# A change to a kernel

A Trainium2 kernel in raw Bass. Each change is traced through the code before it is run; then its result is given, and at the end why.

## The inputs

From the reference program:

~~~python
kernel_name = 'mk_macaron_d1_jaxref_r4_484ca6'
~~~

The reference program's inputs, by name, type and shape:

~~~text
L0_attn_x: float32 [32, 512, 256]
L0_attn_Wq: float32 [256, 256]
L0_attn_Wk: float32 [256, 256]
L0_attn_Wv: float32 [256, 256]
L0_attn_Wf: float32 [256, 256]
L0_attn_g_norm_w: float32 [64]
L0_attn_Wo: float32 [256, 256]
L0_ffn_m1: float32 [256, 64]
L0_ffn_m2: float32 [64, 16, 64]
L0_ffn_mb: float32 [16, 64]
L0_ffn_w1: float32 [256, 16, 64]
L0_ffn_w2: float32 [64, 16, 256]
L0_ffn_b2: float32 [256]
~~~

## The kernel

This version passes the check below. Parts that the changes do not touch are left out, as marked.

~~~python
from contextlib import ExitStack
import concourse.bass as bass
from concourse import mybir
P = 128
class Tile:
    def __init__(self, n0, base, tiles, i=None, unroll=2):
        self.n = n0 if i is None else i * unroll + n0
        self.row = self.n - base
        self.slot = n0 % 2
        self.half = n0 // 2 if i is None else i * (unroll // 2) + n0 // 2
        self.ring = n0 % 4
        self.chunk = (n0 - base) % 4
        self.seq = (n0 - base) // 4 if i is None else i * (unroll // 4) + (n0 - base) // 4
        self.last = base + tiles
    def has(self, lag):
        return not isinstance(self.n, int) or 0 <= self.n - lag < self.last
def after(eng, sem, tile, lag=0):
    if tile.has(lag):
        eng.wait_ge(sem, tile.n + (1 - lag))
def after_dma(eng, sems, tile, lag=0):
    if tile.has(lag):
        eng.wait_ge(sems[tile.slot], tile.half * 16 + 16 * (1 - lag // 2))
def pipeline(eng, stages, tiles, base, unroll, longest_lag):
    low = min(o for _, o in stages)
    high = max(o for _, o in stages)
    def step(s, i=None):
        for stage, offset in stages:
            if i is not None or 0 <= s + offset < tiles:
                stage(Tile(base + s + offset, base, tiles, i, unroll))
    start = -(-(longest_lag - low) // unroll) * unroll
    trips = max((tiles - high - start) // unroll, 0)
    for s in range(-high, start):
        step(s)
    if trips:
        with eng.Fori(0, trips) as i:
            for s in range(unroll):
                step(start + s, i)
    for s in range(start + trips * unroll, tiles - low):
        step(s)
def build(nc, a, out, tiles, d_model, d_ff, d2, d_low, heads):
    f32, f16 = mybir.dt.float32, mybir.dt.float16
    ALU = mybir.AluOpType
    ACT = mybir.ActivationFunctionType
    AX = mybir.AxisListType
    KD = d_model // P
    KF = d_ff // P
    GROUPS = d_ff // d2
    BANK = 512
    EPS = 1e-5
    S_LOW = 64.0
    S_UP = 64.0
    S_DOWN = 16.0
    FFN_SCALE = 0.5 / (S_UP * S_DOWN)
    FLOOR = -3.0e38
    S_ATT = 64.0
    HD = d_model // heads
    PAIRS = d_model // P
    CHUNKS = 4
    GATE = 1.0 / 8.0
    QK_SCALE = float(HD) ** -0.5
    MIDDLE = P // 2
    ctx = ExitStack()
    with ctx:
        def sb(name, shape, dt=f32):
            return ctx.enter_context(nc.sbuf_tensor(name, shape, dt))
        def sem(name):
            return ctx.enter_context(nc.semaphore(name))
        def pair(name):
            return [sem(f"{name}0"), sem(f"{name}1")]
        def psum(scope, name, cols, dt=f32):
            return scope.enter_context(nc.psum_tensor(name, [P, cols], dt))
        ident16 = sb("ident16", [P, P], f16)
        w1_hl = sb("w1_hl", [P, 2, KD, d_ff], f16)
        w2_hl = sb("w2_hl", [P, 2, KF, d_model], f16)
        m1_hl = sb("m1_hl", [P, 2, KD, P], f16)
        m2_high2 = sb("m2_high2", [P, d_ff], f16)
# ... lines 77 to 93 left out
        stats = sb("stats", [P, 2, 6])
        moments = sb("moments", [P, 2, 2])
        var_eps = sb("var_eps", [P, 2, 1])
        rstd = sb("rstd", [P, 2, 1])
        xc = sb("xc", [P, 2, d_model])
        xn_hl = sb("xn_hl", [P, 2, 2, d_model], f16)
        xT_hl = sb("xT_hl", [P, 2, 2, KD, P], f16)
        step = sb("step", [P, 2, GROUPS, d2 + 2], f16)
        low_h1 = sb("low_h1", [P, 2, P], f16)
        names = ["w1", "w2", "m1", "m2", "mb"]
        loaded = {n: sem(f"loaded_{n}") for n in names + ["b2", "wqkfv", "wo", "g"]}
        mb_rows_placed = sem("mb_rows_placed")
        ident_zeroed, ident_made = sem("ident_zeroed"), sem("ident_made")
        consts_set = sem("consts_set")
        highs_made, lows_made = sem("highs_made"), sem("lows_made")
        mb_chain = sem("mb_chain")
        masks_zeroed, masks_made, wo_scaled = sem("masks_zeroed"), sem("masks_made"), sem("wo_scaled")
        with ExitStack() as staging:
            def st(name, shape, dt=f32):
                return staging.enter_context(nc.sbuf_tensor(name, shape, dt))
# ... lines 114 to 126 left out
            with nc.Block() as block:
                @block.sync
                def _(sp):
                    sp.dma_start(m1_f[:, :, 0:d_low],
                                 a["m1"].rearrange("(k p) l -> p k l", p=P)).then_inc(loaded["m1"], 16)
                    sp.dma_start(m1_f[:, :, d_low:P],
                                 a["m1"].rearrange("(k p) l -> p k l", p=P)).then_inc(loaded["m1"], 16)
                    for h in range(2):
                        sp.dma_start(m2_f[h * d_low:(h + 1) * d_low, :],
                                     a["m2"].rearrange("l x y -> l (x y)")).then_inc(loaded["m2"], 16)
                    sp.dma_start(mb_f[:, :], a["mb"].rearrange("(a x) y -> a (x y)", a=1)).then_inc(loaded["mb"], 16)
                    sp.dma_start(w1_f[:, :, :],
                                 a["w1"].rearrange("(k p) x y -> p k (x y)", p=P)).then_inc(loaded["w1"], 16)
                    for h in range(2):
                        sp.dma_start(w2_f[h * d2:(h + 1) * d2, :, :],
                                     a["w2"].rearrange("y (c h) d -> h y c d", h=2)[h]).then_inc(loaded["w2"], 16)
                    sp.dma_start(b2_f[:, :], a["b2"].rearrange("(a d) -> a d", a=1).broadcast_to([P, d_model])
                                 ).then_inc(loaded["b2"], 16)
                    for n, w in enumerate(("Wq", "Wk", "Wf", "Wv")):
                        sp.dma_start(wqkfv_f[:, :, n], a[w].rearrange("(k p) d -> p k d", p=P)
                                     ).then_inc(loaded["wqkfv"], 16)
                    sp.dma_start(wo_f[:, :, :], a["Wo"].rearrange("(k p) d -> p k d", p=P)).then_inc(loaded["wo"], 16)
                    for h in range(P // HD):
                        sp.dma_start(g_f[h * HD:(h + 1) * HD, :], a["g"].rearrange("(v a) -> v a", a=1)
                                     ).then_inc(loaded["g"], 16)
                    sp.wait_ge(mb_chain, 5)
                    sp.wait_ge(consts_set, 1)
                    sp.dma_start(m2_low_mb[d_low:d_low + 3, :], mb_parts[0:1, :, :]).then_inc(mb_rows_placed, 16)
                    sp.wait_ge(mb_rows_placed, 16)
                @block.gpsimd
                def _(pool):
                    nc.gpsimd.memset(ident16[:, :], 0.0).then_inc(ident_zeroed, 1)
                    pool.wait_ge(ident_zeroed, 1)
                    nc.gpsimd.affine_select(out=ident16[:, :], in_=ident16[:, :], compare_op=ALU.not_equal,
                                            fill=1.0, base=0, pattern=[[-1, P]],
                                            channel_multiplier=1).then_inc(ident_made, 1)
                    nc.gpsimd.memset(minus_half[:, :], -0.5)
                    nc.gpsimd.memset(eps_col[:, :], EPS)
                    nc.gpsimd.memset(eps_sum_col[:, :], EPS * HD)
                    nc.gpsimd.memset(restart[:, :], 0.0).then_inc(ident_zeroed, 1)
                    pool.wait_ge(ident_zeroed, 2)
                    nc.gpsimd.memset(restart[:, 0:d_ff:d2], FLOOR).then_inc(ident_made, 1)
                    nc.gpsimd.memset(ident32[:, :], 0.0).then_inc(masks_zeroed, 1)
                    pool.wait_ge(masks_zeroed, 1)
                    nc.gpsimd.affine_select(out=ident32[:, :], in_=ident32[:, :], compare_op=ALU.not_equal,
                                            fill=1.0, base=0, pattern=[[-1, P]],
                                            channel_multiplier=1).then_inc(masks_made, 1)
                    nc.gpsimd.memset(causal[:, :], 1.0).then_inc(masks_zeroed, 1)
                    pool.wait_ge(masks_zeroed, 2)
                    nc.gpsimd.affine_select(out=causal[:, :], in_=causal[:, :], compare_op=ALU.is_ge,
                                            fill=0.0, base=0, pattern=[[1, P]],
                                            channel_multiplier=-1).then_inc(masks_made, 1)
                    nc.gpsimd.memset(half_f[:, :], 1.0).then_inc(masks_zeroed, 1)
                    pool.wait_ge(masks_zeroed, 3)
                    nc.gpsimd.affine_select(out=half_f[:, :], in_=half_f[:, :], compare_op=ALU.is_ge,
                                            fill=0.0, base=MIDDLE - 1, pattern=[[0, P]],
                                            channel_multiplier=-1).then_inc(masks_made, 1)
                    pool.wait_ge(masks_made, 3)
                    nc.gpsimd.tensor_scalar(early16[:, :], half_f[:, :], GATE, None, ALU.mult)
                    nc.gpsimd.tensor_scalar(late16[:, :], half_f[:, :], -GATE, GATE, ALU.mult, ALU.add)
                    nc.gpsimd.tensor_tensor(tri_f[:, :], causal[:, :], half_f[:, :],
                                            ALU.subtract).then_inc(masks_made, 1)
                    pool.wait_ge(masks_made, 4)
                    nc.gpsimd.tensor_scalar(ramp16[:, :], tri_f[:, :], GATE, None, ALU.mult)
                    nc.gpsimd.memset(own_head[:, :], 0.0).then_inc(masks_zeroed, 1)
                    pool.wait_ge(masks_zeroed, 4)
                    for h in range(P // HD):
                        nc.gpsimd.memset(own_head[h * HD:(h + 1) * HD, h * HD:(h + 1) * HD], 1.0
                                         ).then_inc(masks_made, 1)
                @block.scalar
                def _(act):
                    nc.scalar.preload_act_table_set("natural_log_exp_and_others")
                    act.wait_ge(loaded["m1"], 32)
                    nc.scalar.activation(m1_hl[:, 0], m1_f[:, :, :], ACT.Copy, scale=S_LOW).then_inc(highs_made, 1)
                    act.wait_ge(loaded["m2"], 32)
                    nc.scalar.activation(m2_high2[:, :], m2_f[:, :], ACT.Copy, scale=S_LOW).then_inc(highs_made, 1)
                    act.wait_ge(loaded["w1"], 16)
                    nc.scalar.activation(w1_hl[:, 0], w1_f[:, :, :], ACT.Copy, scale=S_UP).then_inc(highs_made, 1)
                    act.wait_ge(loaded["w2"], 32)
                    nc.scalar.activation(w2_hl[:, 0], w2_f[:, :, :], ACT.Copy, scale=S_DOWN).then_inc(highs_made, 1)
                    act.wait_ge(loaded["b2"], 16)
                    nc.scalar.activation(half_b2[:, :], b2_f[:, :], ACT.Copy, scale=0.5).then_inc(highs_made, 1)
                    act.wait_ge(loaded["wqkfv"], 64)
                    nc.scalar.activation(wqkfv_hl[:, 0], wqkfv_f[:, :, :, :].rearrange("p k n d -> p k (n d)"),
                                         ACT.Copy, scale=S_ATT).then_inc(highs_made, 1)
                    act.wait_ge(wo_scaled, 1)
                    nc.scalar.activation(wo_hl[:, 0], wo_f[:, :, :], ACT.Copy, scale=S_ATT).then_inc(highs_made, 1)
                @block.vector
                def _(dve):
                    nc.vector.memset(step[:, :, :, :], 0.0)
                    nc.vector.memset(m2_low_mb[d_low:P, :], 0.0).then_inc(consts_set, 1)
                    nc.vector.memset(low_h1[d_low:P, :, :], S_LOW)
                    dve.wait_ge(loaded["mb"], 16)
                    nc.vector.tensor_scalar(mb_parts[:, 0], mb_f[:, :], S_LOW, None, ALU.mult).then_inc(mb_chain, 1)
                    dve.wait_ge(mb_chain, 1)
                    nc.vector.scalar_tensor_tensor(mb_rest[:, 0], mb_f[:, :], S_LOW, mb_parts[:, 0],
                                                   ALU.mult, ALU.subtract).then_inc(mb_chain, 1)
                    dve.wait_ge(mb_chain, 2)
                    nc.vector.tensor_copy(mb_parts[:, 1], mb_rest[:, 0]).then_inc(mb_chain, 1)
                    dve.wait_ge(mb_chain, 3)
                    nc.vector.tensor_sub(mb_rest[:, 1], mb_rest[:, 0], mb_parts[:, 1]).then_inc(mb_chain, 1)
                    dve.wait_ge(mb_chain, 4)
                    nc.vector.tensor_copy(mb_parts[:, 2], mb_rest[:, 1]).then_inc(mb_chain, 1)
                    dve.wait_ge(highs_made, 1)
                    nc.vector.scalar_tensor_tensor(m1_hl[:, 1], m1_f[:, :, :], S_LOW, m1_hl[:, 0],
                                                   ALU.mult, ALU.subtract)
                    dve.wait_ge(highs_made, 2)
                    nc.vector.scalar_tensor_tensor(m2_low_mb[0:d_low, :], m2_f[0:d_low, :], S_LOW,
                                                   m2_high2[0:d_low, :], ALU.mult, ALU.subtract)
                    dve.wait_ge(highs_made, 3)
                    nc.vector.scalar_tensor_tensor(w1_hl[:, 1], w1_f[:, :, :], S_UP, w1_hl[:, 0],
                                                   ALU.mult, ALU.subtract)
                    dve.wait_ge(highs_made, 4)
                    nc.vector.scalar_tensor_tensor(w2_hl[:, 1], w2_f[:, :, :], S_DOWN, w2_hl[:, 0],
                                                   ALU.mult, ALU.subtract)
                    dve.wait_ge(highs_made, 6)
                    nc.vector.scalar_tensor_tensor(wqkfv_hl[:, 1],
                                                   wqkfv_f[:, :, :, :].rearrange("p k n d -> p k (n d)"), S_ATT,
                                                   wqkfv_hl[:, 0], ALU.mult, ALU.subtract)
                    dve.wait_ge(loaded["wo"], 16)
                    dve.wait_ge(loaded["g"], 32)
                    nc.vector.tensor_scalar(wo_f[:, :, :], wo_f[:, :, :], g_f[:, :], None,
                                            ALU.mult).then_inc(wo_scaled, 1)
                    dve.wait_ge(highs_made, 7)
                    nc.vector.scalar_tensor_tensor(wo_hl[:, 1], wo_f[:, :, :], S_ATT, wo_hl[:, 0],
                                                   ALU.mult, ALU.subtract)
        class Norm:
# ... lines 254 to 260 left out
            def load(self, sp, t, src_t):
                after(sp, self.centred, t, lag=2)
                sp.dma_start(x_in[:, t.slot], src_t[t.row]).then_inc(self.loaded[t.slot], 16)
            def stats(self, dve, t):
                after(dve, self.centred, t, lag=2)
                after(dve, self.var_eps_made, t, lag=2)
                after_dma(dve, self.loaded, t)
                nc.vector.bn_stats(stats[:, t.slot], x_in[:, t.slot]).then_inc(self.stats_made, 1)
            def aggregate(self, dve, t):
                if isinstance(t.n, int):
                    after(dve, self.stats_made, t)
                nc.vector.bn_aggr(moments[:, t.slot], stats[:, t.slot]).then_inc(self.moments_made, 1)
            def centre(self, pool, t):
                after(pool, self.moments_made, t)
                nc.gpsimd.tensor_tensor(var_eps[:, t.slot], moments[:, t.slot, 1:2], eps_col[:, 0:1],
                                        ALU.add).then_inc(self.var_eps_made, 1)
                after(pool, self.var_eps_made, t)
                after(pool, self.low_made, t, lag=2)
                nc.gpsimd.tensor_tensor(rstd[:, t.slot], var_eps[:, t.slot], minus_half[:, 0:1],
                                        ALU.pow).then_inc(self.rstd_made, 1)
                nc.gpsimd.tensor_tensor(xc[:, t.slot], x_in[:, t.slot],
                                        moments[:, t.slot, 0:1].broadcast_to([P, d_model]), ALU.subtract).then_inc(self.centred, 1)
            def high(self, act, t):
                after(act, self.rstd_made, t)
                after(act, self.centred, t)
                after(act, self.xT_done, t, lag=2)
                nc.scalar.activation(xn_hl[:, t.slot, 0], xc[:, t.slot], ACT.Copy,
                                     scale=rstd[:, t.slot]).then_inc(self.high_made, 1)
            def low(self, dve, t):
                after(dve, self.high_made, t)
                nc.vector.scalar_tensor_tensor(xn_hl[:, t.slot, 1], xc[:, t.slot], rstd[:, t.slot],
                                               xn_hl[:, t.slot, 0], ALU.mult,
                                               ALU.subtract).then_inc(self.low_made, 1)
            def transpose(self, pe, t, xT_ps):
                after(pe, self.low_made, t)
                after(pe, self.xT_made, t, lag=1)
                for part in range(2):
                    for k in range(KD):
                        at = (part * KD + k) * P
                        last = nc.tensor.transpose(xT_ps[:, at:at + P],
                                                   xn_hl[:, t.slot, part, k * P:(k + 1) * P], ident16[:, :])
                last.then_inc(self.xT_done, 1)
            def evacuate(self, act, t, xT_ps):
                after(act, self.xT_done, t)
                nc.scalar.activation(xT_hl[:, t.slot], xT_ps, ACT.Copy).then_inc(self.xT_made, 1)
        def three(dst, left, right, blocks):
            last = None
            for k in range(blocks):
                for lp, rp in ((0, 0), (0, 1), (1, 0)):
                    last = nc.tensor.matmul(dst, left(lp, k), right(rp, k), start=(k == 0 and lp == rp),
                                            stop=(k == blocks - 1 and lp == 1))
            return last
        def ffn_phase(src, dst, base):
            src_t = src.rearrange("(t p) d -> t p d", p=P)
            dst_t = dst.rearrange("(t p) d -> t p d", p=P)
            UNROLL, LONGEST_LAG = 8, 2
            scope = ExitStack()
            def fb(name, shape, dt=f32):
                return scope.enter_context(nc.sbuf_tensor(f"{name}_{base}", shape, dt))
            logits_ps = psum(scope, f"logits_ps_{base}", 2 * BANK)
            mid_ps = psum(scope, f"mid_ps_{base}", 2 * BANK)
            hotT_ps = psum(scope, f"hotT_ps_{base}", 2 * BANK, f16)
            front_ps = psum(scope, f"front_ps_{base}", BANK)
            res_ps = psum(scope, f"res_ps_{base}", BANK)
            xT_ps = front_ps[:, 0:BANK // 2].bitcast(f16)
            low_ps = front_ps[:, BANK // 2:BANK // 2 + P]
            low_hl = fb("low_hl", [P, 2, P], f16)
            runmax = fb("runmax", [P, d_ff])
            onehot = fb("onehot", [P, 2, d_ff], f16)
            hotT = fb("hotT", [P, 2, KF, P], f16)
            midT_hl = fb("midT_hl", [P, 2, 2, KF, P], f16)
            with nc.Block() as block:
                @block.sync
                def _(sp):
                    def load_residual(t):
                        after(sp, out_made, t, lag=2)
                        sp.dma_start(x_res[:, t.slot], src_t[t.row]).then_inc(res_loaded[t.slot], 16)
                    def store(t):
                        after(sp, out_made, t)
                        sp.dma_start(dst_t[t.row], x_out[:, t.slot]).then_inc(out_stored[t.slot], 16)
                    pipeline(sp, [(lambda t: norm.load(sp, t, src_t), 4), (load_residual, 0), (store, -1)], tiles, base, UNROLL, LONGEST_LAG)
                    for s in range(2):
                        sp.wait_ge(out_stored[s], 16 * (base + tiles) // 2)
                @block.gpsimd
                def _(pool):
                    def add_bias(t):
                        after_dma(pool, res_loaded, t)
                        nc.gpsimd.tensor_tensor(x_res[:, t.slot], x_res[:, t.slot], half_b2[:, :],
                                                ALU.add).then_inc(res_biased, 1)
                    pipeline(pool, [(lambda t: norm.centre(pool, t), 3), (add_bias, -1)],
                             tiles, base, UNROLL, LONGEST_LAG)
                @block.scalar
                def _(act):
                    def evacuate_hot(t):
                        after(act, hotT_done, t)
                        after(act, masked, t, lag=2)
                        nc.scalar.activation(hotT[:, t.slot], hotT_ps[:, :], ACT.Copy).then_inc(hotT_made, 1)
                    def mid_high(t):
                        after(act, mid_done, t)
                        after(act, res_done, t, lag=2)
                        nc.scalar.activation(midT_hl[:, t.slot, 0], mid_ps[:, :], ACT.Relu).then_inc(mid_high_made, 1)
                    def low_high(t):
                        after(act, low_done, t)
                        after(act, logits_done, t, lag=2)
                        nc.scalar.activation(low_hl[:, t.slot], low_ps, ACT.Copy).then_inc(low_high_made, 1)
                        nc.scalar.activation(low_h1[0:d_low, t.slot], low_ps[0:d_low, :],
                                             ACT.Copy).then_inc(low_h1_made, 1)
                    def evacuate_xT(t):
                        after(act, mid_done, t, lag=2)
                        norm.evacuate(act, t, xT_ps)
                    pipeline(act, [(mid_high, 0), (low_high, 1), (lambda t: norm.high(act, t), 3),
                                   (evacuate_hot, 0), (evacuate_xT, 2)],
                             tiles, base, UNROLL, LONGEST_LAG)
                @block.vector
                def _(dve):
                    def first_max(t):
                        after(dve, logits_done, t)
                        nc.vector.tensor_tensor_scan(runmax[:, :], restart[:, :], logits_ps[:, :], FLOOR,
                                                     ALU.add, ALU.max).then_inc(runmax_made, 1)
                        after(dve, runmax_made, t)
                        groups = runmax[:, :].rearrange("p (g d) -> p g d", g=GROUPS)
                        nc.vector.tensor_tensor(step[:, t.slot, :, 1:d2 + 1], groups,
                                                groups[:, :, d2 - 1:d2].broadcast_to([P, GROUPS, d2]),
                                                ALU.is_equal).then_inc(step_made, 1)
                    def pick(t):
                        after(dve, step_made, t)
                        after(dve, hotT_done, t, lag=2)
                        nc.vector.tensor_tensor(
                            onehot[:, t.slot].rearrange("p (g d) -> p g d", g=GROUPS),
                            step[:, t.slot, :, 1:d2 + 1], step[:, t.slot, :, 0:d2],
                            ALU.subtract).then_inc(onehot_made, 1)
                    def mid_low(t):
                        after(dve, mid_high_made, t)
                        nc.vector.scalar_tensor_tensor(midT_hl[:, t.slot, 1], mid_ps[:, :], 0.0,
                                                       midT_hl[:, t.slot, 0], ALU.max,
                                                       ALU.subtract).then_inc(mid_low_made, 1)
                    def low_low(t):
                        after(dve, low_high_made, t)
                        nc.vector.tensor_tensor(low_hl[d_low:P, t.slot], low_ps[d_low:P, :],
                                                low_hl[d_low:P, t.slot], ALU.subtract).then_inc(low_low_made, 1)
                    def mask(t):
                        after(dve, mid_low_made, t)
                        after(dve, hotT_made, t)
                        nc.vector.tensor_tensor(midT_hl[:, t.slot], midT_hl[:, t.slot],
                                                hotT[:, t.slot:t.slot + 1].broadcast_to([P, 2, KF, P]),
                                                ALU.mult).then_inc(masked, 1)
                    def finish(t):
                        after(dve, res_done, t)
                        after(dve, res_biased, t)
                        after_dma(dve, out_stored, t, lag=2)
                        nc.vector.scalar_tensor_tensor(x_out[:, t.slot],
                                                       res_ps[:, 0:d_model], FFN_SCALE,
                                                       x_res[:, t.slot], ALU.mult, ALU.add).then_inc(out_made, 1)
                    pipeline(dve, [(lambda t: norm.stats(dve, t), 3), (mask, -1), (first_max, 0),
                                   (lambda t: norm.aggregate(dve, t), 3), (pick, 0), (low_low, 1), (mid_low, 0),
                                   (finish, -1), (lambda t: norm.low(dve, t), 3)],
                             tiles, base, UNROLL, LONGEST_LAG)
                @block.tensor
                def _(pe):
                    def mask_logits(t):
                        after(pe, low_low_made, t)
                        after(pe, low_h1_made, t)
                        after(pe, runmax_made, t, lag=1)
                        for c in range(2):
                            cols = slice(c * BANK, (c + 1) * BANK)
                            nc.tensor.matmul(logits_ps[:, cols], low_hl[:, t.slot], m2_high2[:, cols],
                                             start=True, stop=False)
                            last = nc.tensor.matmul(logits_ps[:, cols], low_h1[:, t.slot], m2_low_mb[:, cols],
                                                    start=False, stop=True)
                        last.then_inc(logits_done, 1)
                    def transpose_hot(t):
                        after(pe, onehot_made, t)
                        after(pe, hotT_made, t, lag=1)
                        for c in range(KF):
                            last = nc.tensor.transpose(hotT_ps[:, c * P:(c + 1) * P],
                                                       onehot[:, t.slot, c * P:(c + 1) * P], ident16[:, :])
                        last.then_inc(hotT_done, 1)
                    def up(t):
                        after(pe, mid_high_made, t, lag=1)
                        after(pe, mid_low_made, t, lag=1)
                        for c in range(KF):
                            cols = slice(c * P, (c + 1) * P)
                            last = three(mid_ps[:, cols], lambda p, k: w1_hl[:, p, k, cols],
                                         lambda p, k: xT_hl[:, t.slot, p, k], KD)
                        last.then_inc(mid_done, 1)
                    def low_rank(t):
                        after(pe, norm.xT_made, t)
                        after(pe, low_low_made, t, lag=1)
                        after(pe, low_h1_made, t, lag=1)
                        three(low_ps, lambda p, k: m1_hl[:, p, k], lambda p, k: xT_hl[:, t.slot, p, k],
                              KD).then_inc(low_done, 1)
                    def down(t):
                        after(pe, masked, t)
                        after(pe, out_made, t, lag=1)
                        three(res_ps[:, 0:d_model],
                              lambda p, k: midT_hl[:, t.slot, p, k], lambda p, k: w2_hl[:, p, k],
                              KF).then_inc(res_done, 1)
                    def transpose_x(t):
                        after(pe, low_h1_made, t, lag=1)
                        after(pe, low_low_made, t, lag=1)
                        norm.transpose(pe, t, xT_ps)
                    pipeline(pe, [(mask_logits, 0), (up, 0), (low_rank, 1), (down, -1), (transpose_hot, 0),
                                  (transpose_x, 2)],
                             tiles, base, UNROLL, LONGEST_LAG)
            scope.close()
        def attention_phase(src, dst):
# ... lines 467 to 469 left out
            D = d_model
            scope = ExitStack()
            def fb(name, shape, dt=f32):
                return scope.enter_context(nc.sbuf_tensor(name, shape, dt))
# ... lines 474 to 523 left out
            S = {n: sem(n) for n in (
# ... lines 525 to 536 left out
            def heads_of(ap):
                return ap.rearrange("p (h m) -> p h m", h=heads)
            def pairs_of(ap):
                return ap.rearrange("p (a c) -> p a c", a=PAIRS)
            def per_head(ap):
                return ap.rearrange("p (h a) -> p h a", a=1).broadcast_to([P, heads, HD])
# ... lines 543 to 547 left out
            LATER = range(1, CHUNKS)
            EARLIER = range(0, CHUNKS - 1)
            with nc.Block() as block:
                @block.sync
                def _(sp):
                    def load_residual(t):
                        after(sp, S["att_res_added"], t, lag=2)
                        sp.dma_start(x_res[:, t.slot], src_t[t.row]).then_inc(res_loaded[t.slot], 16)
                    def store(t):
                        after(sp, S["att_res_added"], t)
                        sp.dma_start(dst_t[t.row], x_out[:, t.slot]).then_inc(out_stored[t.slot], 16)
                    pipeline(sp, [(lambda t: norm.load(sp, t, src_t), 4), (store, -2), (load_residual, -1)],
                             tiles, base, UNROLL, LONGEST_LAG)
                    for s in range(2):
                        sp.wait_ge(out_stored[s], 16 * tiles // 2)
                @block.gpsimd
                def _(pool):
                    def gate_low(t):
                        after(pool, S["gate_high"], t)
                        nc.gpsimd.tensor_tensor(gate_hl[:, t.slot, 1], logsig[:, t.slot, 2], gate_hl[:, t.slot, 0],
                                                ALU.subtract).then_inc(S["gate_low"], 1)
                    def swish(t):
                        after(pool, S["sig_made"], t)
                        after(pool, S["o_done"], t, lag=4)
                        nc.gpsimd.tensor_tensor(qk[:, t.ring], qkfv[:, t.ring, 0:2], sig[:, t.slot],
                                                ALU.mult).then_inc(S["qk_made"], 1)
                    def own_decay(t):
                        if t.chunk:
                            after_chunk(pool, S["decay_rows_made"], t, LATER)
                            after(pool, S["L_done"], t, lag=2)
                            nc.gpsimd.tensor_tensor(
                                pairs_of(decay_own[:, t.slot]), pairs_of(decay_rows[:, t.slot]),
                                own_head[:, :].rearrange("p (a c) -> p a c", a=1).broadcast_to([P, PAIRS, P]),
                                ALU.mult).then_inc(S["decay_own_made"], 1)
                    def weight(t):
                        after(pool, S["prob_made"], t)
                        after(pool, S["PtT_done"], t, lag=2)
                        nc.gpsimd.tensor_tensor(Pt[:, t.slot], prob[:, t.slot], expG[:, t.ring],
                                                ALU.mult).then_inc(S["Pt_made"], 1)
                    def rms(t):
                        after(pool, S["o_sum_made"], t)
                        nc.gpsimd.tensor_tensor(o_sum_eps[:, t.slot], o_sum[:, t.slot],
                                                eps_sum_col[:, :].broadcast_to([P, heads]),
                                                ALU.add).then_inc(S["o_sum_eps_made"], 1)
                        after(pool, S["o_sum_eps_made"], t)
                        nc.gpsimd.tensor_tensor(o_rms[:, t.slot], o_sum_eps[:, t.slot],
                                                minus_half[:, :].broadcast_to([P, heads]),
                                                ALU.pow).then_inc(S["o_rms_made"], 1)
                        after(pool, S["o_rms_made"], t)
                        after(pool, S["o_low_made"], t, lag=2)
                        nc.gpsimd.tensor_tensor(heads_of(o_norm[:, t.slot]), heads_of(o_raw[:, t.slot]),
                                                per_head(o_rms[:, t.slot]), ALU.mult).then_inc(S["o_norm_made"], 1)
                    pipeline(pool, [(rms, -2), (gate_low, 1), (lambda t: norm.centre(pool, t), 3), (swish, 1),
                                    (weight, 0), (own_decay, 1)],
                             tiles, base, UNROLL, LONGEST_LAG)
# ... lines 603 to 690 left out
                    def evacuate_xT(t):
                        after(act, S["qk_done"], t, lag=2)
                        norm.evacuate(act, t, xT_ps)
# ... lines 694 to 732 left out
                    def mask_B(t):
                        after(dve, S["o_done"], t, lag=1)
                        mask_heads(B_masked, t, S["B_done"], S["B_made"])
# ... lines 736 to 816 left out
                    def finish(t):
                        after(dve, S["proj_done"], t)
                        after_dma(dve, res_loaded, t)
                        after_dma(dve, out_stored, t, lag=2)
                        nc.vector.scalar_tensor_tensor(x_out[:, t.slot], bank_qk[:, 0:D], HD ** 0.5 / S_ATT,
                                                       x_res[:, t.slot], ALU.mult, ALU.add
                                                       ).then_inc(S["att_res_added"], 1)
# ... lines 824 to 830 left out
                @block.tensor
                def _(pe):
                    def project(dst, t, first, last):
                        return three(dst, lambda p, k: xT_hl[:, t.slot, p, k],
                                     lambda p, k: wqkfv_hl[:, p, k, first * D:last * D], KD)
                    def transpose_Pt(t):
                        after(pe, S["Pt_made"], t)
                        after(pe, S["StT_made"], t, lag=-1)
                        for a in range(PAIRS):
                            last = nc.tensor.transpose(bank_sT[:, a * P:(a + 1) * P], Pt[:, t.slot, a * P:(a + 1) * P],
                                                       ident32[:, :])
                        last.then_inc(S["PtT_done"], 1)
# ... lines 843 to 970 left out
        norm = Norm("ffn")
        res_loaded, out_stored = pair("res_loaded"), pair("out_stored")
        low_done, low_high_made = sem("low_done"), sem("low_high_made")
        low_h1_made, low_low_made = sem("low_h1_made"), sem("low_low_made")
        logits_done, runmax_made, step_made = sem("logits_done"), sem("runmax_made"), sem("step_made")
        onehot_made, mid_done = sem("onehot_made"), sem("mid_done")
        mid_high_made, mid_low_made, masked = sem("mid_high_made"), sem("mid_low_made"), sem("masked")
        hotT_done, hotT_made = sem("hotT_done"), sem("hotT_made")
        res_done, res_biased, out_made = sem("res_done"), sem("res_biased"), sem("out_made")
        x1 = nc.dram_tensor("x1", [tiles * P, d_model], f32, kind="Internal").ap()
        x2 = nc.dram_tensor("x2", [tiles * P, d_model], f32, kind="Internal").ap()
# ... lines 982 to 984 left out
INPUTS = {
# ... lines 986 to 989 left out
def kernel(**inputs):
# ... lines 991 to 996 left out
    for short, name in INPUTS.items():
# ... lines 998 to 1002 left out
        a[short] = nc.dram_tensor(f"in_{name}", arr.shape, _mybir.dt.from_np(arr.dtype), kind="ExternalInput").ap()
    tokens, d_model = arrays["in_L0_attn_x"].shape
    d_low, groups, d2 = arrays["in_L0_ffn_m2"].shape
    heads = d_model // arrays["in_L0_attn_g_norm_w"].shape[0]
    out = nc.dram_tensor("out", (tokens, d_model), _mybir.dt.float32, kind="ExternalOutput").ap()
# ... lines 1008 to 1011 left out
~~~

## The check

Each version is built for the chip and then run in the instruction-level simulator with its race detector on. The run must end, and the outputs must be finite and agree with the reference within bounds. A version can fail by a data race, a semaphore race, a deadlock, NaN or inf, wrong values, a read of memory that it has not written, or a refusal by the build. The simulator fills memory that was never written with NaN and refuses most reads of bytes that still belong to an earlier tile.

## Change 1, to the kernel above

~~~diff
--- before.py
+++ after.py
@@ -38,7 +38,7 @@
     for s in range(start + trips * unroll, tiles - low):
         step(s)
 def build(nc, a, out, tiles, d_model, d_ff, d2, d_low, heads):
-    f32, f16 = mybir.dt.float32, mybir.dt.float16
+    f32, f16, bf16 = mybir.dt.float32, mybir.dt.float16, mybir.dt.bfloat16
     ALU = mybir.AluOpType
     ACT = mybir.ActivationFunctionType
     AX = mybir.AxisListType
@@ -52,6 +52,7 @@
     S_DOWN = 16.0
     FFN_SCALE = 0.5 / (S_UP * S_DOWN)
     FLOOR = -3.0e38
+    FAR_BELOW = -(2.0 ** 40)
     S_ATT = 64.0
     HD = d_model // heads
     PAIRS = d_model // P
@@ -70,6 +71,7 @@
         def psum(scope, name, cols, dt=f32):
             return scope.enter_context(nc.psum_tensor(name, [P, cols], dt))
         ident16 = sb("ident16", [P, P], f16)
+        far_ident = sb("far_ident", [P, P], bf16)
         w1_hl = sb("w1_hl", [P, 2, KD, d_ff], f16)
         w2_hl = sb("w2_hl", [P, 2, KF, d_model], f16)
         m1_hl = sb("m1_hl", [P, 2, KD, P], f16)
@@ -97,13 +99,14 @@
         rstd = sb("rstd", [P, 2, 1])
         xc = sb("xc", [P, 2, d_model])
         xn_hl = sb("xn_hl", [P, 2, 2, d_model], f16)
-        xT_hl = sb("xT_hl", [P, 2, 2, KD, P], f16)
-        step = sb("step", [P, 2, GROUPS, d2 + 2], f16)
+        xT_hl = sb("xT_hl", [P, 4, 2, KD, P], f16)
+        step = sb("step", [P, GROUPS, d2 + 2], bf16)
         low_h1 = sb("low_h1", [P, 2, P], f16)
         names = ["w1", "w2", "m1", "m2", "mb"]
         loaded = {n: sem(f"loaded_{n}") for n in names + ["b2", "wqkfv", "wo", "g"]}
         mb_rows_placed = sem("mb_rows_placed")
         ident_zeroed, ident_made = sem("ident_zeroed"), sem("ident_made")
+        far_zeroed = sem("far_zeroed")
         consts_set = sem("consts_set")
         highs_made, lows_made = sem("highs_made"), sem("lows_made")
         mb_chain = sem("mb_chain")
@@ -160,6 +163,11 @@
                     nc.gpsimd.affine_select(out=ident16[:, :], in_=ident16[:, :], compare_op=ALU.not_equal,
                                             fill=1.0, base=0, pattern=[[-1, P]],
                                             channel_multiplier=1).then_inc(ident_made, 1)
+                    nc.gpsimd.memset(far_ident[:, :], 0.0).then_inc(far_zeroed, 1)
+                    pool.wait_ge(far_zeroed, 1)
+                    nc.gpsimd.affine_select(out=far_ident[:, :], in_=far_ident[:, :], compare_op=ALU.not_equal,
+                                            fill=FAR_BELOW, base=0, pattern=[[-1, P]],
+                                            channel_multiplier=1).then_inc(ident_made, 1)
                     nc.gpsimd.memset(minus_half[:, :], -0.5)
                     nc.gpsimd.memset(eps_col[:, :], EPS)
                     nc.gpsimd.memset(eps_sum_col[:, :], EPS * HD)
@@ -213,7 +221,7 @@
                     nc.scalar.activation(wo_hl[:, 0], wo_f[:, :, :], ACT.Copy, scale=S_ATT).then_inc(highs_made, 1)
                 @block.vector
                 def _(dve):
-                    nc.vector.memset(step[:, :, :, :], 0.0)
+                    nc.vector.memset(step[:, :, :], 0.0)
                     nc.vector.memset(m2_low_mb[d_low:P, :], 0.0).then_inc(consts_set, 1)
                     nc.vector.memset(low_h1[d_low:P, :, :], S_LOW)
                     dve.wait_ge(loaded["mb"], 16)
@@ -302,7 +310,7 @@
                 last.then_inc(self.xT_done, 1)
             def evacuate(self, act, t, xT_ps):
                 after(act, self.xT_done, t)
-                nc.scalar.activation(xT_hl[:, t.slot], xT_ps, ACT.Copy).then_inc(self.xT_made, 1)
+                nc.scalar.activation(xT_hl[:, t.ring], xT_ps, ACT.Copy).then_inc(self.xT_made, 1)
         def three(dst, left, right, blocks):
             last = None
             for k in range(blocks):
@@ -313,21 +321,20 @@
         def ffn_phase(src, dst, base):
             src_t = src.rearrange("(t p) d -> t p d", p=P)
             dst_t = dst.rearrange("(t p) d -> t p d", p=P)
-            UNROLL, LONGEST_LAG = 8, 2
+            UNROLL, LONGEST_LAG = 8, 4
             scope = ExitStack()
             def fb(name, shape, dt=f32):
                 return scope.enter_context(nc.sbuf_tensor(f"{name}_{base}", shape, dt))
             logits_ps = psum(scope, f"logits_ps_{base}", 2 * BANK)
-            mid_ps = psum(scope, f"mid_ps_{base}", 2 * BANK)
-            hotT_ps = psum(scope, f"hotT_ps_{base}", 2 * BANK, f16)
+            mid_ps = [psum(scope, f"mid_ps{s}_{base}", 2 * BANK) for s in range(2)]
             front_ps = psum(scope, f"front_ps_{base}", BANK)
             res_ps = psum(scope, f"res_ps_{base}", BANK)
             xT_ps = front_ps[:, 0:BANK // 2].bitcast(f16)
             low_ps = front_ps[:, BANK // 2:BANK // 2 + P]
+            PER_BANK = BANK // P
             low_hl = fb("low_hl", [P, 2, P], f16)
             runmax = fb("runmax", [P, d_ff])
-            onehot = fb("onehot", [P, 2, d_ff], f16)
-            hotT = fb("hotT", [P, 2, KF, P], f16)
+            unpicked = fb("unpicked", [P, 2, d_ff], bf16)
             midT_hl = fb("midT_hl", [P, 2, 2, KF, P], f16)
             with nc.Block() as block:
                 @block.sync
@@ -338,7 +345,8 @@
                     def store(t):
                         after(sp, out_made, t)
                         sp.dma_start(dst_t[t.row], x_out[:, t.slot]).then_inc(out_stored[t.slot], 16)
-                    pipeline(sp, [(lambda t: norm.load(sp, t, src_t), 4), (load_residual, 0), (store, -1)], tiles, base, UNROLL, LONGEST_LAG)
+                    pipeline(sp, [(lambda t: norm.load(sp, t, src_t), 6), (load_residual, 0), (store, -2)],
+                             tiles, base, UNROLL, LONGEST_LAG)
                     for s in range(2):
                         sp.wait_ge(out_stored[s], 16 * (base + tiles) // 2)
                 @block.gpsimd
@@ -347,18 +355,15 @@
                         after_dma(pool, res_loaded, t)
                         nc.gpsimd.tensor_tensor(x_res[:, t.slot], x_res[:, t.slot], half_b2[:, :],
                                                 ALU.add).then_inc(res_biased, 1)
-                    pipeline(pool, [(lambda t: norm.centre(pool, t), 3), (add_bias, -1)],
+                    pipeline(pool, [(lambda t: norm.centre(pool, t), 5), (add_bias, -1)],
                              tiles, base, UNROLL, LONGEST_LAG)
                 @block.scalar
                 def _(act):
-                    def evacuate_hot(t):
-                        after(act, hotT_done, t)
-                        after(act, masked, t, lag=2)
-                        nc.scalar.activation(hotT[:, t.slot], hotT_ps[:, :], ACT.Copy).then_inc(hotT_made, 1)
                     def mid_high(t):
-                        after(act, mid_done, t)
+                        after(act, mid_picked, t)
                         after(act, res_done, t, lag=2)
-                        nc.scalar.activation(midT_hl[:, t.slot, 0], mid_ps[:, :], ACT.Relu).then_inc(mid_high_made, 1)
+                        nc.scalar.activation(midT_hl[:, t.slot, 0], mid_ps[t.slot][:, :], ACT.Relu
+                                             ).then_inc(mid_high_made, 1)
                     def low_high(t):
                         after(act, low_done, t)
                         after(act, logits_done, t, lag=2)
@@ -366,44 +371,39 @@
                         nc.scalar.activation(low_h1[0:d_low, t.slot], low_ps[0:d_low, :],
                                              ACT.Copy).then_inc(low_h1_made, 1)
                     def evacuate_xT(t):
-                        after(act, mid_done, t, lag=2)
+                        after(act, mid_picked, t, lag=4)
                         norm.evacuate(act, t, xT_ps)
-                    pipeline(act, [(mid_high, 0), (low_high, 1), (lambda t: norm.high(act, t), 3),
-                                   (evacuate_hot, 0), (evacuate_xT, 2)],
+                    pipeline(act, [(lambda t: norm.high(act, t), 4), (low_high, 2), (mid_high, 0),
+                                   (evacuate_xT, 3)],
                              tiles, base, UNROLL, LONGEST_LAG)
                 @block.vector
                 def _(dve):
+                    groups = runmax[:, :].rearrange("p (g d) -> p g d", g=GROUPS)
                     def first_max(t):
                         after(dve, logits_done, t)
                         nc.vector.tensor_tensor_scan(runmax[:, :], restart[:, :], logits_ps[:, :], FLOOR,
                                                      ALU.add, ALU.max).then_inc(runmax_made, 1)
+                    def reached(t):
                         after(dve, runmax_made, t)
-                        groups = runmax[:, :].rearrange("p (g d) -> p g d", g=GROUPS)
-                        nc.vector.tensor_tensor(step[:, t.slot, :, 1:d2 + 1], groups,
+                        nc.vector.tensor_tensor(step[:, :, 1:d2 + 1], groups,
                                                 groups[:, :, d2 - 1:d2].broadcast_to([P, GROUPS, d2]),
                                                 ALU.is_equal).then_inc(step_made, 1)
-                    def pick(t):
+                    def reject(t):
                         after(dve, step_made, t)
-                        after(dve, hotT_done, t, lag=2)
+                        after(dve, mid_picked, t, lag=2)
                         nc.vector.tensor_tensor(
-                            onehot[:, t.slot].rearrange("p (g d) -> p g d", g=GROUPS),
-                            step[:, t.slot, :, 1:d2 + 1], step[:, t.slot, :, 0:d2],
-                            ALU.subtract).then_inc(onehot_made, 1)
+                            unpicked[:, t.slot].rearrange("p (g d) -> p g d", g=GROUPS),
+                            step[:, :, 0:d2], step[:, :, 1:d2 + 1],
+                            ALU.is_ge).then_inc(unpicked_made, 1)
                     def mid_low(t):
                         after(dve, mid_high_made, t)
-                        nc.vector.scalar_tensor_tensor(midT_hl[:, t.slot, 1], mid_ps[:, :], 0.0,
+                        nc.vector.scalar_tensor_tensor(midT_hl[:, t.slot, 1], mid_ps[t.slot][:, :], 0.0,
                                                        midT_hl[:, t.slot, 0], ALU.max,
                                                        ALU.subtract).then_inc(mid_low_made, 1)
                     def low_low(t):
                         after(dve, low_high_made, t)
                         nc.vector.tensor_tensor(low_hl[d_low:P, t.slot], low_ps[d_low:P, :],
                                                 low_hl[d_low:P, t.slot], ALU.subtract).then_inc(low_low_made, 1)
-                    def mask(t):
-                        after(dve, mid_low_made, t)
-                        after(dve, hotT_made, t)
-                        nc.vector.tensor_tensor(midT_hl[:, t.slot], midT_hl[:, t.slot],
-                                                hotT[:, t.slot:t.slot + 1].broadcast_to([P, 2, KF, P]),
-                                                ALU.mult).then_inc(masked, 1)
                     def finish(t):
                         after(dve, res_done, t)
                         after(dve, res_biased, t)
@@ -411,9 +411,10 @@
                         nc.vector.scalar_tensor_tensor(x_out[:, t.slot],
                                                        res_ps[:, 0:d_model], FFN_SCALE,
                                                        x_res[:, t.slot], ALU.mult, ALU.add).then_inc(out_made, 1)
-                    pipeline(dve, [(lambda t: norm.stats(dve, t), 3), (mask, -1), (first_max, 0),
-                                   (lambda t: norm.aggregate(dve, t), 3), (pick, 0), (low_low, 1), (mid_low, 0),
-                                   (finish, -1), (lambda t: norm.low(dve, t), 3)],
+                    pipeline(dve, [(finish, -2), (lambda t: norm.stats(dve, t), 5),
+                                   (first_max, 1), (low_low, 2), (reached, 1),
+                                   (lambda t: norm.aggregate(dve, t), 5), (lambda t: norm.low(dve, t), 4),
+                                   (reject, 1), (mid_low, 0)],
                              tiles, base, UNROLL, LONGEST_LAG)
                 @block.tensor
                 def _(pe):
@@ -428,29 +429,32 @@
                             last = nc.tensor.matmul(logits_ps[:, cols], low_h1[:, t.slot], m2_low_mb[:, cols],
                                                     start=False, stop=True)
                         last.then_inc(logits_done, 1)
-                    def transpose_hot(t):
-                        after(pe, onehot_made, t)
-                        after(pe, hotT_made, t, lag=1)
-                        for c in range(KF):
-                            last = nc.tensor.transpose(hotT_ps[:, c * P:(c + 1) * P],
-                                                       onehot[:, t.slot, c * P:(c + 1) * P], ident16[:, :])
-                        last.then_inc(hotT_done, 1)
                     def up(t):
-                        after(pe, mid_high_made, t, lag=1)
-                        after(pe, mid_low_made, t, lag=1)
+                        after(pe, mid_low_made, t, lag=2)
                         for c in range(KF):
                             cols = slice(c * P, (c + 1) * P)
-                            last = three(mid_ps[:, cols], lambda p, k: w1_hl[:, p, k, cols],
-                                         lambda p, k: xT_hl[:, t.slot, p, k], KD)
-                        last.then_inc(mid_done, 1)
+                            for k in range(KD):
+                                for wp, xp in ((0, 0), (0, 1), (1, 0)):
+                                    nc.tensor.matmul(mid_ps[t.slot][:, cols], w1_hl[:, wp, k, cols],
+                                                     xT_hl[:, t.ring, xp, k],
+                                                     start=(c % PER_BANK == 0 and k == 0 and wp == xp),
+                                                     stop=False, skip_group_check=True)
+                    def pick(t):
+                        after(pe, unpicked_made, t)
+                        for c in range(KF):
+                            cols = slice(c * P, (c + 1) * P)
+                            last = nc.tensor.matmul(mid_ps[t.slot][:, cols], unpicked[:, t.slot, cols],
+                                                    far_ident[:, :], start=False, stop=True,
+                                                    skip_group_check=True)
+                        last.then_inc(mid_picked, 1)
                     def low_rank(t):
                         after(pe, norm.xT_made, t)
                         after(pe, low_low_made, t, lag=1)
                         after(pe, low_h1_made, t, lag=1)
-                        three(low_ps, lambda p, k: m1_hl[:, p, k], lambda p, k: xT_hl[:, t.slot, p, k],
+                        three(low_ps, lambda p, k: m1_hl[:, p, k], lambda p, k: xT_hl[:, t.ring, p, k],
                               KD).then_inc(low_done, 1)
                     def down(t):
-                        after(pe, masked, t)
+                        after(pe, mid_low_made, t)
                         after(pe, out_made, t, lag=1)
                         three(res_ps[:, 0:d_model],
                               lambda p, k: midT_hl[:, t.slot, p, k], lambda p, k: w2_hl[:, p, k],
@@ -459,8 +463,8 @@
                         after(pe, low_h1_made, t, lag=1)
                         after(pe, low_low_made, t, lag=1)
                         norm.transpose(pe, t, xT_ps)
-                    pipeline(pe, [(mask_logits, 0), (up, 0), (low_rank, 1), (down, -1), (transpose_hot, 0),
-                                  (transpose_x, 2)],
+                    pipeline(pe, [(mask_logits, 1), (low_rank, 2), (up, 0), (pick, 0), (transpose_x, 3),
+                                  (down, -1)],
                              tiles, base, UNROLL, LONGEST_LAG)
             scope.close()
         def attention_phase(src, dst):
@@ -831,7 +835,7 @@
                 @block.tensor
                 def _(pe):
                     def project(dst, t, first, last):
-                        return three(dst, lambda p, k: xT_hl[:, t.slot, p, k],
+                        return three(dst, lambda p, k: xT_hl[:, t.ring, p, k],
                                      lambda p, k: wqkfv_hl[:, p, k, first * D:last * D], KD)
                     def transpose_Pt(t):
                         after(pe, S["Pt_made"], t)
@@ -973,9 +977,8 @@
         low_done, low_high_made = sem("low_done"), sem("low_high_made")
         low_h1_made, low_low_made = sem("low_h1_made"), sem("low_low_made")
         logits_done, runmax_made, step_made = sem("logits_done"), sem("runmax_made"), sem("step_made")
-        onehot_made, mid_done = sem("onehot_made"), sem("mid_done")
-        mid_high_made, mid_low_made, masked = sem("mid_high_made"), sem("mid_low_made"), sem("masked")
-        hotT_done, hotT_made = sem("hotT_done"), sem("hotT_made")
+        unpicked_made, mid_picked = sem("unpicked_made"), sem("mid_picked")
+        mid_high_made, mid_low_made = sem("mid_high_made"), sem("mid_low_made")
         res_done, res_biased, out_made = sem("res_done"), sem("res_biased"), sem("out_made")
         x1 = nc.dram_tensor("x1", [tiles * P, d_model], f32, kind="Internal").ap()
         x2 = nc.dram_tensor("x2", [tiles * P, d_model], f32, kind="Internal").ap()
~~~

### Trace

1. The diff, hunk by hunk.
 - `bf16`, `FAR_BELOW = -(2.0 ** 40)` and an SBUF tensor `far_ident` [P, P] bf16 are added.
 - `xT_hl` grows from 2 to 4 slots. `step` loses its slot axis and becomes bf16. A semaphore `far_zeroed` is added.
 - Pool's setup gains a memset and an `affine_select` into `far_ident`, with a second-kind increment on `ident_made`. DVE's `step` memset follows the new shape.
 - `Norm.evacuate` writes `xT_hl[:, t.ring]`.
 - `ffn_phase`: lag constant 4, `mid_ps` as two 2-bank tensors, `hotT_ps`, `onehot` and `hotT` removed, `unpicked` [P, 2, d_ff] bf16 added.
 - SP, Pool, ACT, DVE and PE pipelines get new offsets and orders. `evacuate_hot`, `mask` and `transpose_hot` go; `reached`, `reject` and PE `pick` come.
 - `project` in attention reads `t.ring`. Semaphores `unpicked_made` and `mid_picked` replace five others.

2. Shapes and space. `xT_ps` holds 512 f16 columns for `2*KD*P`, so KD = 2 and d_model = 256. `logits_ps` has 1024 columns, so d_ff = 1024 and KF = 8. `w2_f` fills two halves of d2 partitions, so d2 = 64 and GROUPS = 16. PSUM banks: logits 2, mid 2 + 2, front 1, res 1, which is 8 of 8. SBUF kept across phases changes by +256 (`far_ident`) +2048 (`xT_hl`) −2112 (`step`, 4224 to 2112), about +192 bytes per partition. In the FFN phase `unpicked` replaces `onehot` at 4096 bytes and `hotT` frees 4096. Growth is small.

3. Is the arithmetic of the new mask right? `step` column j+1 is 1 where the running maximum at j equals the group maximum, and column 0 stays 0 from the memset. The test `step[0:d2] is_ge step[1:d2+1]` is false only for 0 against 1, the first maximum. So `unpicked` is 0 exactly where the old difference was 1.
 `pick` computes `unpicked[:, cols].T @ far_ident`, giving [ff, token] with −2^40 where unpicked, which is the layout that `up` writes. A picked element gets a zero sum and keeps its value. An unpicked one is hugely negative; ACT Relu gives 0 and DVE `max` 0 minus 0 gives 0. −2^40 is exact in bf16, and both operands are bf16. The values agree with the old masking.

4. Do the written-bits carry the accumulation? In `up`, start holds for `c % 4 == 0 and k == 0` with (0,0): c = 0 opens bank 0 and c = 4 opens bank 1. The Trainium skill's PSUM page states that a first matmul clears the bits of the whole bank over the quadrants written, and a later one without the flag overwrites clear columns and adds to set ones. M is 128, so all quadrants are cleared. For c = 1, the k = 0 (0,0) matmul overwrites columns 128..255, the next five add, and `pick` adds. No other start falls in that bank between `up(t)` and `pick(t)`, which are adjacent on PE. Closed by `c % PER_BANK == 0 and k == 0 and wp == xp`.

5. `mid_ps` reuse. `up(t)` now waits only `mid_low_made` lag 2. Could ACT still read slot t−2? `mid_low(t-2)` itself waits `mid_high_made(t-2)`, so both readers are done. `mid_high(t)` and `mid_low(t)` are serial, and `up(t+1)` uses other banks. No collision.

6. `xT_hl`, four slots. Unroll 8 is a multiple of 4, so ring = n % 4 inside the loop too. At tile 6, `evacuate_xT` waits `mid_picked >= 3`, meaning tile 2's `pick` has completed. PE order puts `low_rank(2)`, then `up(2)`, before `pick(2)`, and matmuls complete in program order. Is `up(t)` ordered after the write, with no wait of its own? `low_rank(t)` ran two steps earlier on PE after `xT_made(t)`. Closed. In attention both the writer and `project` use the ring; other readers there, if any, are in left-out lines.

7. Front bank. Step s on PE: `low_rank(s+2)`, then `transpose_x(s+3)`, which waits `low_h1_made` and `low_low_made` of s+2 and `xT_made(s+2)`. `low_rank(s+3)` waits `xT_made(s+3)` and both low reads of s+2. ACT's second low read covers partitions below 64 and DVE's covers 64 and up: different quadrants. Closed.

8. DVE neighbours: does `aggregate` still have its order in the loop, where `stats_made` is not waited? The order is `stats(s+5)`, `first_max(s+1)`, `low_low(s+2)`, `reached(s+1)`, `aggregate(s+5)`. `reached` waits `runmax_made`, raised by a scan issued after `bn_stats` on a strict FIFO engine. The wait that moved into `reached` still separates the pair. In straight steps the explicit wait applies.

9. Single `step`: may `reached(t+1)` overwrite while `reject(t)` reads? Before writing, `reached(t+1)` waits for `runmax_made(t+1)`, whose scan follows `reject(t)` on DVE, so the read has finished. `runmax`: the scan of t+1 follows `reject(t)`, which waits `step_made(t)`; the read by `reached(t)` is therefore complete. `unpicked`: `reject(t)` waits `mid_picked` lag 2, the PE read of that slot.

10. Removed waits. `down` waited `masked`; now `mid_low_made`, which implies `mid_high`. `mid_high` still waits `res_done` lag 2 before overwriting `midT_hl`. `x_res`: `load_residual(s)` waits `out_made(s-2)`, the last reader; `add_bias(s-1)` precedes `finish(s-1)` through `res_biased`. `x_in`: `load(s+6)` waits `centred(s+4)`, and centring followed `stats(s+4)` through the moments.

11. Deadlock, middle step s. PE `mask_logits(s+1)` needs `low_low(s+1)` and `runmax(s)`, both from step s−1. `low_rank(s+2)` needs `xT_made(s+2)` from s−1. `pick(s)` needs `reject(s)` from s−1. `transpose_x(s+3)` needs same-step `low_high(s+2)` and `low_low(s+2)`. DVE reaches that after `finish(s-2)` (down at s−1), `stats(s+5)` (load at s−1) and `first_max(s+1)` (mask_logits earlier this step). ACT reaches it after `high(s+4)`, which needs centring at s−1. `mid_high(s)` needs `pick(s)`, before the transpose on PE. `down(s-1)` needs `mid_low(s-1)` and `finish(s-2)`. Each same-step edge points backwards; no cycle.

12. Ends. DVE low = −2 gives start = ceil(6/8)*8 = 8 and ACT low = 0 gives 8; loop tiles minus lag stay non-negative (6−4). The first step for DVE is s = −5 with only `stats(0)` and `aggregate(0)`. The last, s = tiles+1, runs `finish(tiles-1)` only; `store(tiles-1)` matches it.

13. Setup. `far_zeroed` has one increment, waited at 1, before the select. `ident_zeroed` waits at 1 and 2 keep their increments. No printed wait counts `ident_made`. `far_ident` is written on Pool in SBUF in the setup block, ahead of the FFN block that reads it.

14. Weighing: no access was left unordered, no count disagrees, PSUM fits exactly. The riskiest new access is the single-buffered `step`, closed by `after(dve, runmax_made, t)` in `reached`; next is the shared-bank accumulation in `up`, closed by its start condition. Remaining risk lies in left-out attention readers of `xT_hl` and builder checks. A pass is the likelier result.

Verdict before the run: it passes the check (chance of passing: 86 in 100).

### Result

The version passed the check. It also gave the right result on a Trainium2 chip.

## Why change 1 passed

A near version failed with a data race:

~~~text
RaceCondition: Single-core race (core 0)
READ(stats) without proper synchronization with prior op WRITE(stats) which is DVE instruction #106, but this READ is only synchronized with DVE instructions through #101.
Prior Instruction I-1290 : DVE BNStats wait:S[ffn_x_loaded1]>=R[DVE_tmp_1287] out=[dt.float32@stats_set+6:[[12, 128], [1, 6]]] in=[dt.float32@x_in_set+256:[[512, 128], [1, 256]]]  update:S[ffn_stats_made]++1
Current Instruction I-1295 : DVE BNStatsAggregate out=[dt.float32@moments_set+2:[[4, 128], [1, 2]]] in=[dt.float32@stats_set+6:[[12, 128], [1, 6]]]  update:S[ffn_moments_made]++1
~~~

From that version to this one:

~~~diff
--- before.py
+++ after.py
@@ -413,6 +413,6 @@
                                                        x_res[:, t.slot], ALU.mult, ALU.add).then_inc(out_made, 1)
                     pipeline(dve, [(finish, -2), (lambda t: norm.stats(dve, t), 5),
-                                   (first_max, 1), (lambda t: norm.aggregate(dve, t), 5),
-                                   (low_low, 2), (reached, 1), (lambda t: norm.low(dve, t), 4),
+                                   (first_max, 1), (low_low, 2), (reached, 1),
+                                   (lambda t: norm.aggregate(dve, t), 5), (lambda t: norm.low(dve, t), 4),
                                    (reject, 1), (mid_low, 0)],
                              tiles, base, UNROLL, LONGEST_LAG)
~~~

The easiest place to break is `aggregate` inside the hardware loop. Its own wait stands under `if isinstance(t.n, int)`, so in the loop nothing in it waits for `stats_made`. The change splits the old `first_max`, and its `after(dve, runmax_made, t)` moves into `reached`.

The passing order is `stats` (5), `first_max` (1), `low_low` (2), `reached` (1), `aggregate` (5). `reached` waits for the scan that DVE issues after `bn_stats`. DVE is a strict FIFO, so the scan's completion covers the write to `stats`. In the kernel before the change, the same wait sat inside `first_max`, ahead of `aggregate`.

The near version put `aggregate` straight after `first_max`, whose only wait is `logits_done`, a PE semaphore. The message names that pair: I-1290 writes `stats` as DVE #106, and I-1295 reads it synchronized only through #101. The register in I-1290's wait value places it in the loop.

The rule comes from the message and from the Trainium skill's VectorE page: a read after a write on DVE, with no explicit drain between the two, needs a semaphore; the automatic pipeline drain does not make it safe. That page also measured one intervening DVE op as removing the stale read, and here the scan intervenes, so harm to the near version on a chip is not established (not run).

The trace in hindsight. The forecast was right. Step 8 decided it: it asked whether `aggregate` still has an order in the loop and closed that with the wait in `reached`, which is the difference from the near version. Step 14 names single-buffered `step` as riskiest; the same `after(dve, runmax_made, t)` closes both, but the near run shows the `stats` read was the closer edge.

The recounts hold: 8 PSUM banks, +192 bytes, and `mid_picked >= 3` at tile 6.

Step 6 left attention's other readers of `xT_hl` open, and step 14 left the builder checks open; the pass settles both for this version, and the chip's right result supports the values.

To carry over. When a change splits or reorders stages on one DVE queue, check for every write and later read there that a wait between them still covers the write, above all where a stage skips its own wait inside the loop and leans on a neighbour's.
